# A change to a kernel

A Trainium2 kernel in raw Bass. Each change is traced through the code before it is run; then its result is given, and at the end why.

## The inputs

The reference program's inputs, by name, type and shape:

~~~text
L0_attn_inputs: float32 [32, 256, 128]
L0_attn_Wq: float32 [128, 64]
L0_attn_Wk: float32 [128, 64]
L0_attn_Wg1: float32 [128, 16]
L0_attn_Wg2: float32 [16, 64]
L0_attn_Wv: float32 [128, 128]
L0_attn_Wg: float32 [128, 128]
L0_attn_bg: float32 [128]
L0_attn_Wo: float32 [128, 128]
L0_ffn_gate_w: float32 [8, 128]
L0_ffn_w1: float32 [8, 128, 512]
L0_ffn_w2: float32 [8, 512, 128]
~~~

## The kernel

This version passes the check below. Parts that the changes do not touch are left out, as marked.

~~~python
from contextlib import ExitStack
import concourse.bass as bass
import numpy as np
from concourse import mybir
F32 = mybir.dt.float32
F32R = mybir.dt.float32r
BF16 = mybir.dt.bfloat16
I32 = mybir.dt.int32
U32 = mybir.dt.uint32
ALU = mybir.AluOpType
ACT = mybir.ActivationFunctionType
AX = mybir.AxisListType
P = 128
D = 128
H, DK, DV = 16, 4, 8
HK = H * DK
NB, L = 32, 256
TOKENS = NB * L
E, F = 8, 512
# ... lines 20 to 22 left out
UNIT = 512
TL = UNIT // P
UNITS = TOKENS // UNIT
XB = 4
G = 4
TS = 256
ST = TS // P
TILES = (2 * TOKENS - E) // TS + E
REGION = TOKENS + TS
RB = 4
DUMP = E * REGION
ROW = D + 3
F_DEST, F_EXPERT, F_DIFF = D, D + 1, D + 2
NOWHERE = 1.0e6
CG = 4
TT = TOKENS // P
GROUPS = TT // CG
RC = 8
class Step:
    def __init__(self, i, c, m=2):
        self.i, self.c, self.m = i, c, m
    def __add__(self, k):
        return Step(self.i, self.c + k, self.m)
    def __sub__(self, k):
        return Step(self.i, self.c - k, self.m)
    @property
    def n(self):
        return self.i * self.m + self.c
    def of(self, k):
        return self.c % k
    def turns(self, k):
        return self.i * (self.m // k) + self.c // k
    @property
    def par(self):
        return self.of(2)
    @property
    def half(self):
        return self.turns(2)
def wait(eng, sem, value):
    if isinstance(value, int) and value <= 0:
        return
    eng.wait_ge(sem, value)
def steps(eng, first, loop_from, loop_to, last, m, body):
    loop_to -= (loop_to - loop_from) % m
    for s in range(first, loop_from):
        body(Step(s // m, s % m, m), s)
    with eng.Fori(loop_from // m, loop_to // m) as i:
        for c in range(m):
            body(Step(i, c, m), None)
    for s in range(loop_to, last + 1):
# ... lines 73 to 80 stand in the diff
            return ctx.enter_context(nc.sbuf_tensor(name, shape, dt))
        def sb_twice(name, rounded, shape):
            with nc.sbuf_tensor(name, shape, F32) as first:
                pass
            return first, sb(rounded, shape, F32R)
        def sem(name):
            return ctx.enter_context(nc.semaphore(name))
        rows = nc.dram_tensor("expert_rows", (DUMP + TS, ROW), F32).ap()
        ybuf = nc.dram_tensor("expert_out", (2 * TOKENS, D), F32).ap()
# ... lines 90 to 106 stand in the diff
        tri_b = sb("tri_b", [P, 2, P], BF16)
        WK, WQ, WG, WD, WV = range(5)
        wx = sb("wx", [P, WV + G, P])
        wxp = sb("wxp", [P, 2, WV + G, P], F32R)
        wg1t = sb("wg1t", [16, P])
        wg2 = sb("wg2", [16, HK])
        eps = sb("eps", [P, 2])
# ... lines 114 to 120 stand in the diff
        soft = sb("soft", [P, UNIT])
        dec = sb("dec", [P, 2, UNIT])
        kv = sb("kv", [P, G, UNIT])
        state, state_r = sb_twice("state", "state_r", [P, 2, G, UNIT])
        gate = sb("gate", [P, 2, UNIT])
# ... lines 126 to 129 left out
        on = sb("on", [P, 2, UNIT])
        go = sb("go", [P, UNIT])
        st6 = sb("st6", [P, TL, 6])
        mv = sb("mv", [P, TL, 2])
# ... lines 134 to 142 stand in the diff
        mask = sb("mask", [P, 2, TL + 1, E], BF16)
        sbase = sb("sbase", [P, TL, E])
# ... lines 145 to 151 stand in the diff
        padi = sb("padi", [P, E], I32)
        cnti = sb("cnti", [P, E], I32)
        cnts = sb("cnts", [P, E], I32)
# ... lines 155 to 173 left out
        y0 = state[:].rearrange("p u g (t d) -> p (u g) t d", d=D)
        y1 = w1s[:].rearrange("p r (t d) -> p r t d", d=D)
        cs6 = sb("cs6", [P, CG, 6])
# ... lines 177 to 180 left out
        const_in = sem("const_in")
        expert_in = sem("expert_in")
        dump_in = sem("dump_in")
        x_in = [sem(f"x_in{k}") for k in range(XB)]
        setup_pool = sem("setup_pool")
        setup_dve, late_dve = sem("setup_dve"), sem("late_dve")
# ... lines 187 to 193 stand in the diff
            sem(s) for s in ("abs_sb", "sexp_sb", "sln_sb", "lsd_sb", "dec_sb", "gate_sb"))
        kv_sb, scan_sb, qst_sb = sem("kv_sb"), sem("scan_sb"), sem("qst_sb")
        o_ps, osq_sb, hss_sb, hln_sb, hrs_sb, on_sb = (
            sem(s) for s in ("o_ps", "osq_sb", "hss_sb", "hln_sb", "hrs_sb", "on_sb"))
        on_t, go_sb, wo_ps = sem("on_t"), sem("go_sb"), sem("wo_ps")
# ... lines 199 to 209 stand in the diff
        bx_ps, bx_sb, bw_sb = sem("bx_ps"), sem("bx_sb"), sem("bw_sb")
        h_ps, h_sb, yo_ps, yo_sb = (sem(s) for s in ("h_ps", "h_sb", "yo_ps", "yo_sb"))
        fth_sb, fchain, field_read = sem("fth_sb"), sem("fchain"), sem("field_read")
        returned = [sem(f"returned{k}") for k in range(RB)]
        y_in = [sem(f"y_in{k}") for k in range(RC)]
        ya_ps, yr_sb, cchain, cln_sb, crs_sb, csh_sb, co_sb, cl_sb = (
            sem(s) for s in ("ya_ps", "yr_sb", "cchain", "cln_sb", "crs_sb", "csh_sb", "co_sb", "cl_sb"))
# ... lines 217 to 223 stand in the diff
            eng.sem_inc(pool_passed if eng is nc.gpsimd else dve_passed, 1)
        @block.sync
        def _(sp):
            def load_x(s, k):
# ... lines 228 to 235 stand in the diff
            for k in range(1, XB):
                load_x(Step(0, k, XB), k)
            sp.dma_start(w1s[:], w1.rearrange("e d f -> d e f")).then_inc(expert_in, 16)
            for e in range(E):
                sp.dma_start(w2s[:, e], w2[e].rearrange("(t p) d -> p t d", p=P)).then_inc(expert_in, 16)
            sp.wait_ge(setup_pool, 4)
            sp.dma_start(rows[DUMP:DUMP + TS, :].rearrange("(p t) d -> p t d", p=P), padrow[:]).then_inc(dump_in, 16)
            steps(sp, XB, XB, UNITS, UNITS - 1, XB, load_x)
            sp.wait_ge(pad_sb, 1)
            for e in range(E):
# ... lines 246 to 253 stand in the diff
            def load_rows(s, k):
                if not has(k, 0, TILES):
                    return
                wait(sp, bx_ps, s.n - RB + 1)
                wait(sp, field_read, s.n - RB + 1)
                at = sp.value_load(row_i[0:1, bass.ds(s.n, 1)], min_val=0, max_val=DUMP)
                sp.dma_start(xl[:, s.of(RB)], rows[bass.ds(at, TS), :].rearrange("(p t) d -> p t d", p=P)
                             ).then_inc(rows_in[s.of(RB)], 16)
            steps(sp, 0, 4, TILES, TILES - 1, RB, load_rows)
            for r, q in enumerate(returned):
                sp.wait_ge(q, len(range(r, TILES, RB)) * ST * 16)
            yv = ybuf.rearrange("(c p t) d -> c p (t d)", c=2, p=P)
            def load_y(s):
                if s < GROUPS:
                    wait(sp, ya_ps if s > RC else yr_sb, max(s - RC, 1) if s >= RC else 0)
                    for c, buf in enumerate((y0, y1)):
                        sp.dma_start(buf[:, s % RC].rearrange("p t d -> p (t d)"),
                                     yv[c, :, s * CG * D:(s + 1) * CG * D]).then_inc(y_in[s % RC], 16)
# ... lines 272 to 278 stand in the diff
                load_y(s + RC)
                store(s)
            sp.wait_ge(stored, GROUPS * 16)
        @block.gpsimd
        def _(pool):
            nc.gpsimd.memset(padrow[:, :, 0:D], 0.0).then_inc(setup_pool, 1)
            nc.gpsimd.memset(padrow[:, :, F_DIFF:ROW], 0.0).then_inc(setup_pool, 1)
            nc.gpsimd.memset(padrow[:, :, F_DEST:F_DEST + 1], NOWHERE).then_inc(setup_pool, 1)
# ... lines 287 to 310 stand in the diff
                s = s - 2
                pool.wait_ge(yo_sb, (s.n + 1) * ST)
                settle(pool)
                for t in range(ST):
                    pool.indirect_dma_start(
                        out=ybuf, out_offset=bass.IndirectOffsetOnAxis(ap=fdst[:, s.of(RB), t:t + 1], axis=0),
                        in_=yo[:, s.of(RB), t, :], in_offset=None, bounds_check=2 * TOKENS - 1,
# ... lines 318 to 324 stand in the diff
        @block.scalar
        def _(act):
            nc.scalar.preload_act_table_set("natural_log_exp_and_others")
# ... lines 328 to 336 stand in the diff
                act.wait_ge(d_ps, s.n + 1)
                wait(act, dec_sb, s.n)
                nc.scalar.activation(soft[:], dbank, ACT.Abs).then_inc(abs_sb, 1)
            def softplus(s, k):
# ... lines 341 to 343 left out
                nc.scalar.activation(soft[:], soft[:], ACT.Exp, scale=-1.0).then_inc(sexp_sb, 1)
                act.wait_ge(sexp_sb, s.n + 1)
                nc.scalar.activation(soft[:], soft[:], ACT.Ln, bias=1.0).then_inc(sln_sb, 1)
# ... lines 347 to 380 left out
            def head_root(s, k):
                if has(k, 0, UNITS):
                    act.wait_ge(hss_sb, s.n + 1)
                    wait(act, on_sb, s.n)
                    root(hss[:], hln[:], hrs[:], eps[:, 1:2], hln_sb, hrs_sb, s.n)
            def layer_root(s, k):
                if has(k, 0, UNITS):
                    act.wait_ge(lchain, (s.n + 1) * 8)
                    wait(act, y_sb, s.n * TL)
                    root(mv[:, :, 1], lln[:], lrs[:], eps[:, 0:1], lln_sb, lrs_sb, s.n)
            def layer_apply(s, k):
# ... lines 392 to 442 stand in the diff
                if k == UNITS:
                    split_lead()
                softplus(s + 1, kn)
                layer_root(s - 1, k1)
            steps(act, *SA, body)
# ... lines 448 to 457 left out
            def weigh(s, k):
# ... lines 459 to 464 left out
                for t in range(ST):
                    nc.scalar.activation(yo[:, s.of(RB), t, :], ps[:, 5 + s.par, t * D:(t + 1) * D], ACT.Copy,
                                         scale=fw[:, s.of(RB), t:t + 1]).then_inc(yo_sb, 1)
# ... lines 468 to 479 left out
            def final_root(s):
                if s < GROUPS:
                    act.wait_ge(cchain, (s + 1) * (2 * CG))
                    wait(act, cl_sb, s - 1)
                    root(cmv[:, s % 2, :, 1], cln[:], crs[:, s % 2], eps[:, 0:1], cln_sb, crs_sb, s)
            def final_apply(s):
                if not 0 <= s < GROUPS:
# ... lines 487 to 493 stand in the diff
                final_root(s)
                final_apply(s - 1)
        @block.tensor
        def _(pe):
            pe.wait_ge(const_in, 16 * len(CONSTS))
            def turn(bank, src, tiles, done):
# ... lines 500 to 510 stand in the diff
                    if done is k_ps and m == 2:
                        pe.wait_ge(xrest_sb, s.n + 1)
                    mm = nc.tensor.matmul(bank, wxp[:, a, w, :], xt[:, s.par, b], start=(m == 0), stop=(m == 2))
                mm.then_inc(done, 1)
            def keys(s, k):
                if has(k, 0, UNITS):
                    pe.wait_ge(xt_sb, s.n + 1)
                    wait(pe, kv_sb, s.n * G)
# ... lines 519 to 531 left out
            def values(s, k, g):
                if has(k, 0, UNITS):
                    free = (k_sb, lsd_sb, q_sb, kv_sb)[g]
                    pe.wait_ge(free, s.n * G + 1 if g == 3 else s.n + 1)
                    project(s, vbank[g], WV + g, v_ps)
            def heads(s, k):
                if not has(k, 0, UNITS):
# ... lines 539 to 544 stand in the diff
                                              cen[:, g, :], start=(g == 0), stop=(g == G - 1))
                mm.then_inc(o_ps, 1)
# ... lines 547 to 587 stand in the diff
                    nc.tensor.matmul(pbank[:, t * E:], tri_b[:, 1, :], m[:, 0:(TL - t) * E],
                                     start=False, stop=False)
                for t in range(TL):
                    mm = nc.tensor.matmul(pbank[:, t * E:(t + 1) * E], tri_b[:, 1, :], m[:, TL * E:],
                                          start=False, stop=(t == TL - 1))
                mm.then_inc(pos_ps, 1)
# ... lines 594 to 620 stand in the diff
            steps(pe, 0, XB, UNITS - 2, UNITS + 1, XB, body)
            pe.wait_ge(carry_sb, UNITS + 1)
            nc.tensor.matmul(obank[:, 0:E], tri_b[:, 1, :], mask[:, UNITS % 2, TL, :], start=True, stop=True
                             ).then_inc(cnt_ps, 1)
            def turn_rows(s, k):
                if has(k, 0, TILES):
                    pe.wait_ge(rows_in[s.of(RB)], (s.turns(RB) + 1) * 16)
                    wait(pe, bx_sb, (s.n - 1) * 2)
                    turn(ps[:, 4 + 3 * s.par, :], lambda t: xl[:, s.of(RB), t, 0:D], ST, bx_ps)
            def hidden(s, k):
# ... lines 631 to 635 left out
                for f in range(FT):
                    for m, (a, b) in enumerate(PARTS):
                        mm = nc.tensor.matmul(ps[:, 2 * s.par + f // 2, (f % 2) * TS:(f % 2 + 1) * TS],
# ... lines 639 to 642 left out
            def outputs(s, k):
# ... lines 644 to 648 left out
                for t in range(ST):
                    for f in range(FT):
                        mm = nc.tensor.matmul(
# ... lines 652 to 657 left out
            def bodyb(s, k):
                k1, k2, kn = (None,) * 3 if k is None else (k - 1, k - 2, k + 1)
# ... lines 660 to 673 left out
        def _(dve):
# ... lines 675 to 690 left out
            dve.wait_ge(setup_dve, 7 + G)
            v.tensor_tensor(wxp[:, 1, 0:WV], wx[:, 0:WV], wxp[:, 0, 0:WV].bitcast(F32), ALU.subtract
                            ).then_inc(setup_dve, 1)
            def log_sigmoid_d(s, k):
                if has(k, 0, UNITS):
                    dve.wait_ge(sln_sb, s.n + 1)
                    v.scalar_tensor_tensor(out=soft[:], in0=dbank, scalar=0.0, in1=soft[:], op0=ALU.min,
                                           op1=ALU.subtract).then_inc(lsd_sb, 1)
# ... lines 699 to 705 stand in the diff
                    dve.wait_ge(w1hi_sb, n + 1)
                    v.tensor_tensor(w1lo[:, e:e + 2, :], w1s[:, e:e + 2, :], w1hi[:, e:e + 2, :].bitcast(F32),
                                    ALU.subtract).then_inc(w1lo_sb, 1)
            def keys_values(s, k, g):
                if has(k, 0, UNITS):
                    if g == 0:
                        dve.wait_ge(k_sb, s.n + 1)
                    dve.wait_ge(v_ps, s.n * G + g + 1)
                    wait(dve, scan_sb, (s.n - 1) * G + g + 1)
# ... lines 715 to 735 left out
            def head_apply(s, k):
                if has(k, 0, UNITS):
                    dve.wait_ge(hrs_sb, s.n + 1)
                    wait(dve, on_t, s.n - 1)
                    v.scalar_tensor_tensor(out=on[:, s.par].rearrange("p (h e) -> p h e", e=DV),
                                           in0=obank.rearrange("p (h e) -> p h e", e=DV), scalar=DV ** 0.5,
                                           in1=hrs[:].unsqueeze(2).to_broadcast([P, TL * H, DV]),
                                           op0=ALU.mult, op1=ALU.mult).then_inc(on_sb, 1)
            def apply_gate(s, k):
                if has(k, 0, UNITS):
                    dve.wait_ge(on_t, s.n + 1)
                    dve.wait_ge(gate_sb, s.n + 1)
                    wait(dve, wo_ps, s.n)
                    v.tensor_tensor(go[:], tbank, gate[:, s.par], ALU.mult).then_inc(go_sb, 1)
            def layer_stats(s, k):
                if not has(k, 0, UNITS):
# ... lines 752 to 758 stand in the diff
                    v.bn_aggr(mv[:, t, :], st6[:, t, :]).then_inc(lchain, 1)
            def layer_shift(s, k):
                if has(k, 0, UNITS):
                    dve.wait_ge(lrs_sb, s.n + 1)
                    wait(dve, y_sb, s.n * TL)
                    v.scalar_tensor_tensor(out=lsh[:], in0=mv[:, :, 0], scalar=-1.0, in1=lrs[:],
                                           op0=ALU.mult, op1=ALU.mult).then_inc(lsh_sb, 1)
# ... lines 766 to 775 stand in the diff
                dve.wait_ge(rchain, s.n * 9 + TL)
# ... lines 777 to 786 stand in the diff
                dve.wait_ge(rchain, s.n * 9 + 8)
# ... lines 788 to 793 stand in the diff
                dve.wait_ge(rchain, (s.n + 1) * 9)
                v.tensor_tensor(mask[:, s.par, 0:TL], oneh[:, :, 0, :], oneh[:, :, 1, :], ALU.add).then_inc(mask_sb, 1)
            def mask_sums(s, k):
                if not has(k, 0, UNITS):
                    return
                dve.wait_ge(mask_sb, s.n + 1)
                dve.wait_ge(carry_sb, s.n + 1)
                wait(dve, pos_ps, s.n)
                with nc.allow_low_precision(reason="counts up to TT are exact"):
                    v.tensor_reduce(mask[:, 1 - s.par, TL, :], mask[:, s.par].rearrange("p t e -> p e t"), AX.X,
                                    ALU.add).then_inc(carry_sb, 1)
            def slots(s, k):
                if not has(k, 0, UNITS):
                    return
                dve.wait_ge(pos_ps, s.n + 1)
                v.tensor_tensor(sbase[:], pbank.rearrange("p (t e) -> p t e", e=E),
                                iota_e[:, 1:2, :].to_broadcast([P, TL, E]), ALU.add).then_inc(schain, 1)
                dve.wait_ge(schain, s.n * 2 + 1)
                v.tensor_tensor(sprod[:], oneh[:], sbase[:].unsqueeze(2).to_broadcast([P, TL, 2, E]), ALU.mult
# ... lines 813 to 858 stand in the diff
            def link(ins):
                n[0] += 1
                ins.then_inc(tchain, 1)
                dve.wait_ge(tchain, n[0])
            def over_t(a):
                return a.unsqueeze(1).to_broadcast([P, TILES, E])
            def over_e(a):
                return a.unsqueeze(2).to_broadcast([P, TILES, E])
            dve.wait_ge(cnt_ps, 1)
            v.tensor_tensor(padi[:], obank[:, 0:E], iota_e[:, 1, :], ALU.add).then_inc(pad_sb, 1)
            link(v.tensor_scalar(cnti[:], obank[:, 0:E], float(TS - 1), None, ALU.add))
            link(v.tensor_scalar(cnts[:], cnti[:], TS.bit_length() - 1, None, ALU.arith_shift_right))
            link(v.tensor_copy(ntf[:], cnts[:]))
            link(v.tensor_tensor_scan(tend[:], iota_e[:, 2, :], ntf[:], 0.0, ALU.mult, ALU.add))
            link(v.scalar_tensor_tensor(out=tstep[:], in0=ntf[:], scalar=-float(TS), in1=iota_e[:, 3, :],
                                        op0=ALU.mult, op1=ALU.add))
            link(v.tensor_tensor(tge[:], over_e(iot[:]), over_t(tend[:]), ALU.is_ge))
            link(v.tensor_tensor(tgs[:], tge[:], over_t(tstep[:]), ALU.mult))
            v.tensor_reduce(texp[:], tge[:], AX.X, ALU.add).then_inc(tchain, 1)
# ... lines 878 to 922 left out
            def bodyb(s, k):
                kn = None if k is None else k + 1
                split_rows(s + 1, kn)
                copy_weights(s + 1, kn)
                fields(s, k)
            steps(dve, *SB, bodyb)
# ... lines 929 to 943 stand in the diff
                dve.wait_ge(yr_sb, s + 1)
# ... lines 945 to 951 stand in the diff
                dve.wait_ge(cchain, s * (2 * CG) + CG)
                wait(dve, csh_sb, s - 1)
                settle(dve)
                for t in range(CG):
                    v.bn_aggr(cmv[:, s % 2, t, :], cs6[:, t, :]).then_inc(cchain, 1)
# ... lines 957 to 969 left out
_OUT = (P, TT, D)
def kernel(L0_attn_inputs, L0_attn_Wq, L0_attn_Wk, L0_attn_Wg1, L0_attn_Wg2, L0_attn_Wv, L0_attn_Wg, L0_attn_bg,
           L0_attn_Wo, L0_ffn_gate_w, L0_ffn_w1, L0_ffn_w2):
    import concourse.bacc as _bacc
# ... lines 974 to 980 stand in the diff
    }
    head_of_row = np.tile(np.repeat(np.arange(H), DK), 2)
    j_of_row = np.repeat(np.arange(2), HK)
    head_of_col, dv_of_col = np.repeat(np.arange(H), DV), np.tile(np.arange(DV), H)
    same_head = head_of_row[:, None, None] == head_of_col[None, None, :]
    same_dv = (2 * np.arange(G)[None, :, None] + j_of_row[:, None, None]) == dv_of_col[None, None, :]
    center = (same_head * (same_dv - 1.0 / DV)).astype(f32)
    triangle = np.stack([np.triu(np.ones((P, P), f32), 1), np.ones((P, P), f32)], 1)
    steps_ = np.where(np.arange(E) < E - 1, REGION, 2 * DUMP)
    numbers = np.broadcast_to(np.stack([np.arange(E), np.arange(E) * REGION, np.ones(E), steps_]).astype(f32),
                              (P, 4, E))
    def beside(widths, *parts):
        parts = [np.asarray(a).reshape(P, n) for a, n in zip(parts, widths.values(), strict=True)]
        return np.ascontiguousarray(np.concatenate(parts, 1))
# ... lines 995 to 1003 stand in the diff
    out = nc.dram_tensor("out", _OUT, F32, kind="ExternalOutput").ap()
    build(nc, out=out, **aps)
    r = _run(nc, [arrays], core_ids=[0])
    return r.results[0]["out"].transpose(1, 0, 2).reshape(np.asarray(L0_attn_inputs).shape)
~~~

## The check

Each version is built for the chip and then run in the instruction-level simulator with its race detector on. The run must end, and the outputs must be finite and agree with the reference within bounds. A version can fail by a data race, a semaphore race, a deadlock, NaN or inf, wrong values, a read of memory that it has not written, or a refusal by the build. The simulator fills memory that was never written with NaN and refuses most reads of bytes that still belong to an earlier tile.

## Change 1, to the kernel above

~~~diff
--- before.py
+++ after.py
@@ -73,8 +73,9 @@
         body(Step(s // m, s % m, m), s)
 def has(s, k, count):
     return s is None or 0 <= s - k < count
-SETUP = {"ident": P, "Wg1": 16, "Wv": D, "bg": 1}
-OTHERS = {"center": G * P, "tri": 2 * P, "numbers": 4 * E, "Wo": D, "gate_w": E}
+DE = D + E
+SETUP = {"ident": P, "gate_w": E, "Wg1": 16, "Wv": D, "bg": 1}
+OTHERS = {"center": G * P, "tri": 2 * P, "numbers": 4 * E, "WoT": D, "Wo": D, "Wo_gate": E}
 def build(nc, x, projections, setup, others, Wg2, w1, w2, out):
     with ExitStack() as ctx:
         def sb(name, shape, dt=F32):
@@ -90,17 +91,20 @@
         ps = ctx.enter_context(nc.psum_tensor("ps", [P, 8, 512], F32))
         kbank, dbank, zbank, qbank = (ps[:, b, :] for b in range(4))
         vbank = (kbank, dbank, qbank, kbank)
-        tbank, obank, wbank = ps[:, 4, :], ps[:, 5, :], ps[:, 6, :]
-        lbank = ps[:, 7, 0:TL * E]
-        pbank = ps[:, 7, 64:64 + TL * E]
+        tbank, obank = ps[:, 4, :], ps[:, 5, :]
+        wrows = [ps[:, 6 + t // 2, t % 2 * DE:(t % 2 + 1) * DE] for t in range(TL)]
+        wbank, lbank = [w[:, 0:D] for w in wrows], [w[:, D:DE] for w in wrows]
+        pbank = obank[:, 0:TL * E]
         def columns(name, widths):
             whole, parts, at = sb(name, [P, sum(widths.values())]), [], 0
             for width in widths.values():
                 parts.append(whole[:, at:at + width])
                 at += width
             return whole, parts
-        setup_c, (idn, wg1, wv_c, bgc) = columns("setup_c", SETUP)
-        others_c, (cen, tri_f, iota_e, wo, gw) = columns("others_c", OTHERS)
+        setup_c, (idn, gw, wg1, wv_c, bgc) = columns("setup_c", SETUP)
+        others_c, (cen, tri_f, iota_e, wot, wo, wogw) = columns("others_c", OTHERS)
+        idn_gw = setup_c[:, 0:DE]
+        wo_wogw = others_c[:, sum(OTHERS.values()) - DE:]
         wv = wv_c.rearrange("p (g j h) -> p g j h", g=G, j=2)
         cen = cen.rearrange("p (g d) -> p g d", g=G)
         iota_e = iota_e.rearrange("p (n e) -> p n e", e=E)
@@ -114,7 +118,7 @@
         w1s, w1lo = sb_twice("w1s", "w1lo", [P, E, F])
         w1hi = sb("w1hi", [P, E, F], F32R)
         w2s = sb("w2s", [P, E, FT, D])
-        xs = sb("xs", [P, XB, TL, D])
+        xs = sb("xs", [P, XB, UNIT])
         xt = sb("xt", [P, 2, 2, UNIT], F32R)
         ks = sb("ks", [P, 2, UNIT])
         qs = sb("qs", [P, 2, UNIT])
@@ -134,9 +138,8 @@
         lln = sb("lln", [P, TL])
         lrs = sb("lrs", [P, TL])
         lsh = sb("lsh", [P, TL])
-        ys = sb("ys", [P, 2, TL, ROW])
-        yres = sb("yres", [P, TT, D])
-        yt = sb("yt", [P, UNIT])
+        yres = sb("yres", [P, TT, ROW])
+        diff = sb("diff", [P, TL])
         m8 = sb("m8", [P, TL, 8])
         i8 = sb("i8", [P, TL, 8], U32)
         oneh = sb("oneh", [P, TL, 2, E])
@@ -145,7 +148,6 @@
         sprod = sb("sprod", [P, TL, 2, E])
         slot = sb("slot", [P, 2, TL * 2], I32)
         dest_i = sb("dest_i", [P, TT], I32)
-        dest = sb("dest", [P, TT])
         padrow = sb("padrow", [P, ST, ROW])
         iot_i = sb("iot_i", [P, TILES], I32)
         iot = sb("iot", [P, TILES])
@@ -187,7 +189,7 @@
         pool_passed, dve_passed = sem("pool_passed"), sem("dve_passed")
         wg1t_ps = sem("wg1t_ps")
         wdec_ps = sem("wdec_ps")
-        xt_ps, xt_sb, xrest_sb = sem("xt_ps"), sem("xt_sb"), sem("xrest_sb")
+        xt_sb, xrest_sb = sem("xt_sb"), sem("xrest_sb")
         k_ps, d_ps, q_ps, z_ps, v_ps = (sem(s) for s in ("k_ps", "d_ps", "q_ps", "z_ps", "v_ps"))
         k_sb, q_sb = sem("k_sb"), sem("q_sb")
         abs_sb, sexp_sb, sln_sb, lsd_sb, dec_sb, gate_sb = (
@@ -199,11 +201,12 @@
         lchain, lln_sb, lrs_sb, lsh_sb, y_sb = (
             sem(s) for s in ("lchain", "lln_sb", "lrs_sb", "lsh_sb", "y_sb"))
         w1hi_sb, w1lo_sb = sem("w1hi_sb"), sem("w1lo_sb")
-        y_t, yt_sb, lg_ps, yres_sb = sem("y_t"), sem("yt_sb"), sem("lg_ps"), sem("yres_sb")
+        gw_ps, gw_sb, wogw_ps, diff_sb = (
+            sem(s) for s in ("gw_ps", "gw_sb", "wogw_ps", "diff_sb"))
         rchain, mask_sb = sem("rchain"), sem("mask_sb")
         carry_sb, pos_ps, schain, slot_sb, field_sb, ef_sb, dest_sb = (
             sem(s) for s in ("carry_sb", "pos_ps", "schain", "slot_sb", "field_sb", "ef_sb", "dest_sb"))
-        scattered = [sem("scattered0"), sem("scattered1")]
+        scattered = sem("scattered")
         cnt_ps, tchain, pad_sb, table_sb, padded = (
             sem(s) for s in ("cnt_ps", "tchain", "pad_sb", "table_sb", "padded"))
         rows_in = [sem(f"rows_in{k}") for k in range(RB)]
@@ -217,7 +220,7 @@
         ysum_sb, stored = sem("ysum_sb"), sem("stored")
         CONSTS = [(setup_c[:], setup), (wg2[:], Wg2), (wx[:, WK:WG + 1, :], projections), (others_c[:], others)]
         SET_UP = 8 + G
-        SA = (0, 4, UNITS - 2, UNITS + 1, 2)
+        SA = (0, XB, UNITS - 2, UNITS + 1, XB)
         SB = (0, 4, TILES - 1, TILES + 1, RB)
         block = ctx.enter_context(nc.Block())
         def settle(eng):
@@ -228,8 +231,7 @@
                 if not has(k, 0, UNITS):
                     return
                 wait(sp, wo_ps, s.n - XB + 1)
-                sp.dma_start(xs[:, s.of(XB)], x[bass.ds(s.n, 1)].rearrange("u p t d -> (u p) t d")
-                             ).then_inc(x_in[s.of(XB)], 16)
+                sp.dma_start(xs[:, s.of(XB)], x[bass.ds(s.n, 1)].rearrange("u p n -> (u p) n")).then_inc(x_in[s.of(XB)], 16)
             load_x(Step(0, 0, XB), 0)
             for dst, src in CONSTS:
                 sp.dma_start(dst, src).then_inc(const_in, 16)
@@ -246,8 +248,7 @@
                 at = sp.value_load(padi[0:1, e:e + 1], min_val=0, max_val=DUMP - TS)
                 sp.dma_start(rows[bass.ds(at, TS), :].rearrange("(p t) d -> p t d", p=P),
                              padrow[:]).then_inc(padded, 16)
-            for q in scattered:
-                sp.wait_ge(q, UNITS // 2 * TL * 2 * 16)
+            sp.wait_ge(scattered, UNITS * TL * 2 * 16)
             sp.wait_ge(padded, 16 * E)
             sp.wait_ge(dump_in, 16)
             sp.wait_ge(table_sb, 2)
@@ -272,7 +273,7 @@
             def store(s):
                 sp.wait_ge(co_sb, (s + 1) * (CG - 1))
                 sp.wait_ge(cl_sb, s + 1)
-                sp.dma_start(out[:, s * CG:(s + 1) * CG, :], yres[:, s * CG:(s + 1) * CG, :]).then_inc(stored, 16)
+                sp.dma_start(out[:, s * CG:(s + 1) * CG, :], yres[:, s * CG:(s + 1) * CG, 0:D]).then_inc(stored, 16)
             for s in range(RC):
                 load_y(s)
             for s in range(GROUPS):
@@ -287,24 +288,21 @@
             nc.gpsimd.memset(padrow[:, :, F_EXPERT:F_EXPERT + 1], -1.0).then_inc(setup_pool, 1)
             nc.gpsimd.iota(iot_i[:], [[1, TILES]], base=0, channel_multiplier=0).then_inc(setup_pool, 1)
             nc.gpsimd.iota(dest_i[:], [[1, TT]], base=TOKENS // 2, channel_multiplier=TT).then_inc(setup_pool, 1)
-            def scatter(s, k):
-                if not has(k, 0, UNITS):
-                    return
-                pool.wait_ge(y_sb, (s.n + 1) * TL)
-                pool.wait_ge(field_sb, s.n + 1)
-                pool.wait_ge(ef_sb, s.n + 1)
-                pool.wait_ge(dest_sb, s.n + 1)
-                pool.wait_ge(slot_sb, s.n + 1)
+            def scatter(s):
+                pool.wait_ge(y_sb, (s + 1) * TL)
+                pool.wait_ge(field_sb, s + 1)
+                pool.wait_ge(ef_sb, s + 1)
+                pool.wait_ge(dest_sb, 1)
+                pool.wait_ge(slot_sb, s + 1)
                 settle(pool)
                 for t in range(TL):
                     for c in range(2):
                         m = 2 * t + c
                         pool.indirect_dma_start(
-                            out=rows, out_offset=bass.IndirectOffsetOnAxis(ap=slot[:, s.par, m:m + 1], axis=0),
-                            in_=ys[:, s.par, t, :], in_offset=None).then_inc(scattered[s.par], 16)
-            def body(s, k):
-                scatter(s - 2, None if k is None else k - 2)
-            steps(pool, *SA, body)
+                            out=rows, out_offset=bass.IndirectOffsetOnAxis(ap=slot[:, s % 2, m:m + 1], axis=0),
+                            in_=yres[:, s * TL + t, :], in_offset=None).then_inc(scattered, 16)
+            for s in range(UNITS):
+                scatter(s)
             def give_back(s, k):
                 if not has(k, 2, TILES):
                     return
@@ -318,7 +316,7 @@
                         oob_is_err=False).then_inc(returned[s.of(RB)], 16)
             steps(pool, *SB, give_back)
             for s in range(GROUPS):
-                last = yres[:, s * CG + CG - 1, :]
+                last = yres[:, s * CG + CG - 1, 0:D]
                 pool.wait_ge(csh_sb, s + 1)
                 nc.gpsimd.tensor_scalar(last, last, crs[:, s % 2, CG - 1:CG], csh[:, s % 2, CG - 1:CG],
                                         ALU.mult, ALU.add).then_inc(cl_sb, 1)
@@ -328,9 +326,9 @@
             act.wait_ge(const_in, 16 * len(CONSTS))
             def copy_xt(s, k):
                 if has(k, 0, UNITS):
-                    act.wait_ge(xt_ps, s.n + 1)
+                    act.wait_ge(x_in[s.of(XB)], (s.turns(XB) + 1) * 16)
                     wait(act, v_ps, (s.n - 1) * G)
-                    nc.scalar.activation(xt[:, s.par, 0], tbank, ACT.Copy).then_inc(xt_sb, 1)
+                    nc.scalar.activation(xt[:, s.par, 0], xs[:, s.of(XB)], ACT.Copy).then_inc(xt_sb, 1)
             def softplus_in(s, k):
                 if not has(k, 0, UNITS):
                     return
@@ -392,51 +390,33 @@
                 if not has(k, 0, UNITS):
                     return
                 act.wait_ge(lsh_sb, s.n + 1)
-                if k is None or k >= 2:
-                    act.wait_ge(scattered[s.par], s.half * (TL * 2 * 16))
-                    act.wait_ge(yres_sb, s.n - 1)
-                    act.wait_ge(y_t, s.n - 1)
                 for t in range(TL):
-                    nc.scalar.activation(ys[:, s.par, t, 0:D], wbank[:, t * D:(t + 1) * D], ACT.Identity,
-                                         bias=lsh[:, t:t + 1], scale=lrs[:, t:t + 1]).then_inc(y_sb, 1)
+                    nc.scalar.activation(yres[:, bass.ds(s.n * TL + t, 1), 0:D].rearrange("p a d -> p (a d)"),
+                                         wbank[t], ACT.Identity, bias=lsh[:, t:t + 1], scale=lrs[:, t:t + 1]
+                                         ).then_inc(y_sb, 1)
             def split_lead():
                 act.wait_ge(expert_in, 16 * (1 + E))
                 for e in range(0, E, 2):
                     nc.scalar.activation(w1hi[:, e:e + 2, :], w1s[:, e:e + 2, :], ACT.Copy).then_inc(w1hi_sb, 1)
-            def copy_yt(s, k):
-                if has(k, 0, UNITS):
-                    act.wait_ge(y_t, s.n + 1)
-                    wait(act, lg_ps, s.n)
-                    nc.scalar.activation(yt[:], tbank, ACT.Copy).then_inc(yt_sb, 1)
-            def keep_y(s, k):
-                if has(k, 0, UNITS):
-                    act.wait_ge(y_sb, (s.n + 1) * TL)
-                    nc.scalar.activation(yres[:, bass.ds(s.n * TL, TL), :], ys[:, s.par, :, 0:D],
-                                         ACT.Copy).then_inc(yres_sb, 1)
             def row_fields(s, k):
                 if not has(k, 0, UNITS):
                     return
                 act.wait_ge(rchain, s.n * 9 + 8)
-                if k is None or k >= 2:
-                    act.wait_ge(scattered[s.par], s.half * (TL * 2 * 16))
-                nc.scalar.activation(ys[:, s.par, :, F_DEST], dest[:, bass.ds(s.n * TL, TL)], ACT.Copy
-                                     ).then_inc(dest_sb, 1)
-                nc.scalar.activation(ys[:, s.par, :, F_EXPERT], i8[:, :, 0], ACT.Copy).then_inc(ef_sb, 1)
-            copy_xt(Step(0, 0), 0)
+                nc.scalar.activation(yres[:, bass.ds(s.n * TL, TL), F_EXPERT], i8[:, :, 0], ACT.Copy
+                                     ).then_inc(ef_sb, 1)
+            copy_xt(Step(0, 0, XB), 0)
             act.wait_ge(setup_dve, SET_UP)
             for stage in (copy_k, softplus_in, copy_q, softplus):
-                stage(Step(0, 0), 0)
+                stage(Step(0, 0, XB), 0)
             def body(s, k):
                 k1, k2, kn = (None,) * 3 if k is None else (k - 1, k - 2, k + 1)
                 decay_exp(s, k)
                 layer_apply(s - 2, k2)
                 square(s - 1, k1)
-                copy_yt(s - 2, k2)
                 head_root(s - 1, k1)
                 copy_xt(s + 1, kn)
                 gates(s, k)
                 copy_k(s + 1, kn)
-                keep_y(s - 2, k2)
                 softplus_in(s + 1, kn)
                 copy_q(s + 1, kn)
                 row_fields(s - 2, k2)
@@ -487,7 +467,7 @@
                     return
                 act.wait_ge(csh_sb, s + 1)
                 for t in range(CG - 1):
-                    row = yres[:, s * CG + t, :]
+                    row = yres[:, s * CG + t, 0:D]
                     nc.scalar.activation(row, row, ACT.Identity, bias=csh[:, s % 2, t:t + 1],
                                          scale=crs[:, s % 2, t:t + 1]).then_inc(co_sb, 1)
             for s in range(GROUPS + 1):
@@ -500,11 +480,6 @@
                 for t in range(tiles):
                     mm = nc.tensor.transpose(bank[:, t * P:(t + 1) * P], src(t), idn)
                 mm.then_inc(done, 1)
-            def turn_x(s, k):
-                if has(k, 0, UNITS):
-                    pe.wait_ge(x_in[s.of(XB)], (s.turns(XB) + 1) * 16)
-                    wait(pe, yt_sb, s.n - 2)
-                    turn(tbank, lambda t: xs[:, s.of(XB), t, :], TL, xt_ps)
             PARTS = ((0, 0), (1, 0), (0, 1))
             def project(s, bank, w, done):
                 for m, (a, b) in enumerate(PARTS):
@@ -539,6 +514,8 @@
                     return
                 pe.wait_ge(qst_sb, (s.n + 1) * G)
                 wait(pe, on_sb, s.n)
+                if k is None or k >= 2:
+                    pe.wait_ge(schain, (s.n - 2) * 2 + 1)
                 for t in range(TL):
                     for g in range(G):
                         mm = nc.tensor.matmul(obank[:, t * P:(t + 1) * P], state[:, s.par, g, t * P:(t + 1) * P],
@@ -547,41 +524,29 @@
             def turn_o(s, k):
                 if has(k, 0, UNITS):
                     pe.wait_ge(on_sb, s.n + 1)
-                    wait(pe, yt_sb, s.n)
-                    wait(pe, xrest_sb, s.n + 3 if k is None else min(s.n + 3, UNITS))
+                    wait(pe, go_sb, s.n)
                     turn(tbank, lambda t: on[:, s.par, t * P:(t + 1) * P], TL, on_t)
             def residual(s, k):
                 if has(k, 0, UNITS):
                     wait(pe, y_sb, s.n * TL)
-                    nc.tensor.matmul(wbank, idn, xs[:, s.of(XB)].rearrange("p t d -> p (t d)"),
-                                     start=True, stop=False)
+                    wait(pe, rchain, s.n * 9)
+                    for t in range(TL):
+                        nc.tensor.matmul(wrows[t], xs[:, s.of(XB), t * P:(t + 1) * P], idn_gw,
+                                         start=(t % 2 == 0), stop=False, skip_group_check=True)
             def project_o(s, k):
                 if not has(k, 0, UNITS):
                     return
                 pe.wait_ge(go_sb, s.n + 1)
                 for t in range(TL):
-                    mm = nc.tensor.matmul(wbank[:, t * P:(t + 1) * P], go[:, t * P:(t + 1) * P], wo,
-                                          start=False, stop=(t == TL - 1))
+                    mm = nc.tensor.matmul(wrows[t], go[:, t * P:(t + 1) * P], wo_wogw,
+                                          start=False, stop=(t % 2 == 1), skip_group_check=True)
                 mm.then_inc(wo_ps, 1)
-            def turn_y(s, k):
-                if has(k, 0, UNITS):
-                    pe.wait_ge(y_sb, (s.n + 1) * TL)
-                    pe.wait_ge(go_sb, s.n + 1)
-                    turn(tbank, lambda t: ys[:, s.par, t, 0:D], TL, y_t)
-            def logits(s, k):
-                if not has(k, 0, UNITS):
-                    return
-                pe.wait_ge(yt_sb, s.n + 1)
-                wait(pe, schain, s.n * 2)
-                for t in range(TL):
-                    mm = nc.tensor.matmul(lbank[:, t * E:(t + 1) * E], yt[:, t * P:(t + 1) * P], gw,
-                                          start=True, stop=True)
-                mm.then_inc(lg_ps, 1)
             def positions(s, k):
                 if not has(k, 0, UNITS):
                     return
                 pe.wait_ge(mask_sb, s.n + 1)
                 wait(pe, carry_sb, s.n + 1)
+                pe.wait_ge(on_sb, s.n + 2 if k is None else min(s.n + 2, UNITS))
                 m = mask[:, s.par].rearrange("p t e -> p (t e)")
                 nc.tensor.matmul(pbank, tri_b[:, 0, :], m[:, 0:TL * E], start=True, stop=False)
                 for t in range(1, TL):
@@ -594,27 +559,27 @@
             nc.tensor.transpose(tbank[0:16, 0:P], wg1, idn).then_inc(wg1t_ps, 1)
             pe.wait_ge(setup_dve, 1)
             nc.tensor.matmul(obank[:, 0:HK], wg1t[:], wg2[:], start=True, stop=True).then_inc(wdec_ps, 1)
-            turn_x(Step(0, 0, XB), 0)
+            nc.tensor.matmul(ps[:, 6, 0:E], tri_f[:, P:2 * P], gw, start=True, stop=True).then_inc(gw_ps, 1)
             pe.wait_ge(setup_dve, SET_UP)
             for stage in (keys, decays, gate_inputs, queries):
                 stage(Step(0, 0, XB), 0)
             pe.wait_ge(setup_dve, SET_UP + 1)
             values(Step(0, 0, XB), 0, 0)
+            pe.wait_ge(gw_sb, 1)
+            nc.tensor.matmul(ps[:, 7, 0:E], wot, gw, start=True, stop=True).then_inc(wogw_ps, 1)
+            pe.wait_ge(gw_sb, 2)
             def body(s, k):
                 k1, k2, kn = (None,) * 3 if k is None else (k - 1, k - 2, k + 1)
                 values(s, k, 1)
-                turn_y(s - 2, k2)
                 values(s, k, 2)
                 values(s, k, 3)
-                turn_x(s + 1, kn)
-                logits(s - 2, k2)
-                residual(s - 1, k1)
                 keys(s + 1, kn)
                 turn_o(s - 1, k1)
+                positions(s - 2, k2)
                 decays(s + 1, kn)
                 gate_inputs(s + 1, kn)
                 queries(s + 1, kn)
-                positions(s - 2, k2)
+                residual(s - 1, k1)
                 project_o(s - 1, k1)
                 values(s + 1, kn, 0)
                 heads(s, k)
@@ -699,7 +664,7 @@
             def split_x(s, k):
                 if has(k, 0, UNITS):
                     dve.wait_ge(xt_sb, s.n + 1)
-                    v.tensor_tensor(xt[:, s.par, 1], tbank, xt[:, s.par, 0].bitcast(F32), ALU.subtract
+                    v.tensor_tensor(xt[:, s.par, 1], xs[:, s.of(XB)], xt[:, s.par, 0].bitcast(F32), ALU.subtract
                                     ).then_inc(xrest_sb, 1)
             def split_rest():
                 for n, e in enumerate(range(0, E, 2)):
@@ -752,7 +717,7 @@
                     return
                 dve.wait_ge(wo_ps, s.n + 1)
                 for t in range(TL):
-                    v.bn_stats(st6[:, t, :], wbank[:, t * D:(t + 1) * D]).then_inc(lchain, 1)
+                    v.bn_stats(st6[:, t, :], wbank[t]).then_inc(lchain, 1)
                 dve.wait_ge(lchain, s.n * 8 + TL)
                 settle(dve)
                 for t in range(TL):
@@ -766,10 +731,11 @@
             def top_logits(s, k):
                 if not has(k, 0, UNITS):
                     return
-                dve.wait_ge(lg_ps, s.n + 1)
+                dve.wait_ge(wo_ps, s.n + 1)
+                wait(dve, diff_sb, s.n)
                 settle(dve)
                 for t in range(TL):
-                    v.max(m8[:, t, :], lbank[:, t * E:(t + 1) * E]).then_inc(rchain, 1)
+                    v.max(m8[:, t, :], lbank[t]).then_inc(rchain, 1)
             def top_experts(s, k):
                 if not has(k, 0, UNITS):
                     return
@@ -777,10 +743,8 @@
                 wait(dve, ef_sb, s.n)
                 settle(dve)
                 for t in range(TL):
-                    v.max_index(i8[:, t, :], m8[:, t, :], lbank[:, t * E:(t + 1) * E]).then_inc(rchain, 1)
-                if k is None or k >= 2:
-                    dve.wait_ge(scattered[s.par], s.half * (TL * 2 * 16))
-                v.tensor_tensor(ys[:, s.par, :, F_DIFF], m8[:, :, 1], m8[:, :, 0], ALU.subtract).then_inc(field_sb, 1)
+                    v.max_index(i8[:, t, :], m8[:, t, :], lbank[t]).then_inc(rchain, 1)
+                v.tensor_tensor(diff[:], m8[:, :, 1], m8[:, :, 0], ALU.subtract).then_inc(diff_sb, 1)
             def one_hots(s, k):
                 if not has(k, 0, UNITS):
                     return
@@ -788,6 +752,12 @@
                 v.tensor_tensor(oneh[:], iota_e[:, 0:1, :].unsqueeze(1).to_broadcast([P, TL, 2, E]),
                                 i8[:, :, 0:2].unsqueeze(3).to_broadcast([P, TL, 2, E]),
                                 ALU.is_equal).then_inc(rchain, 1)
+            def row_diff(s, k):
+                if has(k, 0, UNITS):
+                    dve.wait_ge(diff_sb, s.n + 1)
+                    dve.wait_ge(lrs_sb, s.n + 1)
+                    v.tensor_tensor(yres[:, bass.ds(s.n * TL, TL), F_DIFF], diff[:], lrs[:], ALU.mult
+                                    ).then_inc(field_sb, 1)
             def masks(s, k):
                 if not has(k, 0, UNITS):
                     return
@@ -813,46 +783,52 @@
                                 ).then_inc(schain, 1)
                 dve.wait_ge(schain, s.n * 2 + 2)
                 if k is None or k >= 2:
-                    dve.wait_ge(scattered[s.par], s.half * (TL * 2 * 16))
+                    dve.wait_ge(scattered, (s.n - 1) * (TL * 2 * 16))
                 with nc.allow_low_precision(reason="whole numbers"):
                     v.tensor_reduce(slot[:, s.par], sprod[:].rearrange("p t c e -> p (t c) e"), AX.X, ALU.add
                                     ).then_inc(slot_sb, 1)
-            split_x(Step(0, 0), 0)
+            split_x(Step(0, 0, XB), 0)
+            dve.wait_ge(gw_ps, 1)
+            v.scalar_tensor_tensor(out=gw, in0=ps[:, 6, 0:E], scalar=-1.0 / D, in1=gw, op0=ALU.mult, op1=ALU.add
+                                   ).then_inc(gw_sb, 1)
             v.tensor_tensor(wxp[:, 1, WV:], wx[:, WV:], wxp[:, 0, WV:].bitcast(F32), ALU.subtract
                             ).then_inc(setup_dve, 1)
             v.memset(mask[:, 0, TL, :], 0.0).then_inc(carry_sb, 1)
             v.tensor_copy(tri_b[:].rearrange("p a q -> p (a q)"), tri_f).then_inc(late_dve, 1)
             dve.wait_ge(setup_pool, 6)
             v.tensor_copy(iot[:], iot_i[:]).then_inc(late_dve, 1)
-            v.tensor_copy(dest[:], dest_i[:]).then_inc(late_dve, 1)
+            v.tensor_copy(yres[:, :, F_DEST], dest_i[:]).then_inc(dest_sb, 1)
+            dve.wait_ge(wogw_ps, 1)
+            v.tensor_copy(wogw, ps[:, 7, 0:E]).then_inc(gw_sb, 1)
             def body(s, k):
                 k1, k2, kn = (None,) * 3 if k is None else (k - 1, k - 2, k + 1)
                 log_sigmoid_d(s, k)
                 layer_shift(s - 2, k2)
                 keys_values(s, k, 0)
                 scan(s, k, 0)
+                top_logits(s - 2, k2)
                 keys_values(s, k, 1)
                 product(s, k, 0)
                 head_sum(s - 1, k1)
+                top_experts(s - 2, k2)
                 keys_values(s, k, 2)
                 scan(s, k, 1)
+                one_hots(s - 2, k2)
                 keys_values(s, k, 3)
+                row_diff(s - 2, k2)
                 product(s, k, 1)
                 split_x(s + 1, kn)
                 if k == UNITS + 1:
                     split_rest()
-                top_logits(s - 2, k2)
+                masks(s - 2, k2)
                 head_apply(s - 1, k1)
-                top_experts(s - 2, k2)
                 scan(s, k, 2)
-                one_hots(s - 2, k2)
+                mask_sums(s - 2, k2)
                 product(s, k, 2)
                 scan(s, k, 3)
-                masks(s - 2, k2)
                 apply_gate(s - 1, k1)
+                slots(s - 2, k2)
                 product(s, k, 3)
-                mask_sums(s - 2, k2)
-                slots(s - 2, k2)
                 layer_stats(s - 1, k1)
             steps(dve, *SA, body)
             n = [0]
@@ -929,15 +905,15 @@
             def final_add(s):
                 if s >= GROUPS:
                     return
-                group = yres[:, s * CG:(s + 1) * CG, :].rearrange("p t d -> p (t d)")
+                group = yres[:, s * CG:(s + 1) * CG, 0:D]
                 if s == 0:
                     dve.wait_ge(y_in[0], 32)
                     v.tensor_tensor(y0[:, 0], y0[:, 0], y1[:, 0], ALU.add).then_inc(ysum_sb, 1)
                     dve.wait_ge(ysum_sb, 1)
-                    v.tensor_tensor(group, group, y0[:, 0].rearrange("p t d -> p (t d)"), ALU.add).then_inc(yr_sb, 1)
+                    v.tensor_tensor(group, group, y0[:, 0], ALU.add).then_inc(yr_sb, 1)
                 else:
                     dve.wait_ge(ya_ps, s)
-                    v.tensor_tensor(group, ps[:, s % 4, :], group, ALU.add).then_inc(yr_sb, 1)
+                    v.tensor_tensor(group, ps[:, s % 4, :].rearrange("p (t d) -> p t d", d=D), group, ALU.add).then_inc(yr_sb, 1)
             def final_stats(s):
                 if not 0 <= s < GROUPS:
                     return
@@ -945,7 +921,7 @@
                 wait(dve, cchain, s * (2 * CG))
                 settle(dve)
                 for t in range(CG):
-                    v.bn_stats(cs6[:, t, :], yres[:, s * CG + t, :]).then_inc(cchain, 1)
+                    v.bn_stats(cs6[:, t, :], yres[:, s * CG + t, 0:D]).then_inc(cchain, 1)
             def final_aggr(s):
                 if not 0 <= s < GROUPS:
                     return
@@ -974,7 +950,7 @@
     from concourse.bass_utils import run_bass_kernel_spmd as _run
     f32 = np.float32
     arrays = {
-        "x": np.ascontiguousarray(np.asarray(L0_attn_inputs).reshape(UNITS, TL, P, D).transpose(0, 2, 1, 3)),
+        "x": np.ascontiguousarray(np.asarray(L0_attn_inputs).reshape(UNITS, UNIT, D).transpose(0, 2, 1)),
         "Wg2": np.ascontiguousarray(L0_attn_Wg2),
         "w1": np.ascontiguousarray(L0_ffn_w1),
         "w2": np.ascontiguousarray(L0_ffn_w2),
@@ -995,9 +971,9 @@
     Wk, Wq = np.asarray(L0_attn_Wk), np.asarray(L0_attn_Wq)
     arrays["projections"] = np.ascontiguousarray(np.stack(
         [np.concatenate([Wk, Wk], 1), np.concatenate([Wq, Wq], 1), np.asarray(L0_attn_Wg)], 1))
-    arrays["setup"] = beside(SETUP, np.eye(P, dtype=f32), L0_attn_Wg1,
+    arrays["setup"] = beside(SETUP, np.eye(P, dtype=f32), np.asarray(L0_ffn_gate_w).T, L0_attn_Wg1,
                              np.asarray(L0_attn_Wv).reshape(D, H, G, 2).transpose(0, 2, 3, 1), L0_attn_bg)
-    arrays["others"] = beside(OTHERS, center, triangle, numbers, L0_attn_Wo, np.asarray(L0_ffn_gate_w).T)
+    arrays["others"] = beside(OTHERS, center, triangle, numbers, np.asarray(L0_attn_Wo).T, L0_attn_Wo, np.zeros((P, E), f32))
     nc = _bacc.Bacc("TRN2", target_bir_lowering=False, num_devices=1)
     aps = {n: nc.dram_tensor(n, a.shape, mybir.dt.from_np(a.dtype), kind="ExternalInput").ap()
            for n, a in arrays.items()}
~~~

### Trace

1. Hunks, in order.
- Constants: `gate_w` moves beside `ident`; `WoT` and `Wo_gate` are new.
- PSUM: `wrows[t]` is 136 columns, with t=0,1 in bank 6 and t=2,3 in bank 7. `wbank` and `lbank` are slices of it. `pbank` moves from bank 7 to bank 5, inside `obank`.
- `xs` becomes [P,XB,UNIT]. `ys`, `yt` and `dest` go, `yres` gets ROW columns, and `diff` is new.
- Semaphores: `xt_ps`, `y_t`, `yt_sb`, `lg_ps` and `yres_sb` go. `gw_ps`, `gw_sb`, `wogw_ps` and `diff_sb` come. `scattered` shrinks from two to one.
- SP: x load shape, total wait on `scattered`, store of `0:D`.
- Pool: `scatter` is unrolled and reads `yres`.
- ACT: `copy_xt` reads `xs`, `layer_apply` writes `yres`, `copy_yt` and `keep_y` go.
- PE: `turn_x`, `turn_y` and `logits` go. `residual` goes per t, and `project_o` writes `wrows[t]`. `positions` and `heads` get waits.
- DVE: `gw` and `wogw` setup, `top_logits` waits on `wo_ps`, `row_diff` is new, the body is reordered, and `slots` waits on the single semaphore.
- Final stage and host: `0:D` slices, x transposed on the host.

2. Layout and algebra. `idn_gw = setup_c[:, 0:DE]` covers ident (128) and gate_w (8). The last 136 columns of `others_c` are Wo and Wo_gate. x arrives as [D, token], so `xs.T @ [I|gw]` gives x and x·gw. `wot` as lhsT gives Wo @ gw. Subtracting the column mean of gw replaces the layer mean, and the positive rstd does not change the ranking. `row_diff` multiplies the difference by `lrs`. The values agree.

3. Setup order. PE issues the ones matmul to bank 6 (`gw_ps`) before it waits for SET_UP. DVE waits `gw_ps` 1, rewrites `gw` and raises `gw_sb` to 1. PE then multiplies into bank 7, DVE copies to `wogw`, and `gw_sb` reaches 2. `pe.wait_ge(gw_sb, 2)` stands before the body, so the first `residual` and `project_o` see `gw` and `wogw` written.

4. Are the accumulation flags sound with two rows per bank? t=0 starts bank 6 and clears its bits. t=1 has start=False on clear bits and overwrites. t=2 and 3 do the same in bank 7. `project_o` then adds. The Trainium skill's PSUM page states this per bank and quadrant, so the idiom holds. 272 columns fit in 512.

5. Reuse of banks 6 and 7. `residual(n)` waits `y_sb` ≥ 4n and `rchain` ≥ 9n. Those cover `layer_apply`, `max`, `max_index` and the one-hots of unit n-1. `bn_stats` is earlier in the same chain. Writes are ordered after reads.
Are ACT and DVE reads of these banks kept apart? `layer_apply` waits `lsh_sb`, and `top_logits` waits `wo_ps` and follows `layer_shift` on DVE. Nothing orders ACT's read of `wbank[t]` against DVE's read of `lbank[t]`, in the same bank. The PSUM page says that even two reads collide on hardware. Whether the detector treats two reads as a fault is not shown, so this is a possible fault of kind B.

6. `pbank` inside `obank`, in the loop. `positions(n)` waits `on_sb` ≥ n+2, so `head_apply(n+1)` has finished with bank 5. `heads(s)` waits `schain` ≥ (s-2)*2+1, after the slots read of unit s-2. In the body PE runs `positions(s-2)` before `heads(s)`. DVE runs `masks`, `head_apply`, `mask_sums`, `apply_gate`, then `slots`. No cycle appears. `positions` needs head_apply(s-1), which needs `on_t` ≥ s-2, from a `turn_o` already issued.

7. After the loop, PE waits only `carry_sb` ≥ UNITS+1 = 17 and writes `obank[:, 0:E]` with start=True. `carry_sb` gets 1 from setup plus 16 from `mask_sums`, so 17 comes with `mask_sums(15)`. DVE runs `slots(15)` after that and reads `pbank`, now `obank[:, 0:32]`. The matmul waits for no `schain`, and body k=17 has no active `heads` that would wait. A PE write and a DVE read of the same columns are unordered, at the very end of the attention stage. Formerly `pbank` was in bank 7. This is a true data race.

8. `yres` and `xs`. `xs` slot reuse waits `wo_ps` ≥ n-XB+1. `project_o` follows `residual` on PE, and `copy_xt` and `split_x` precede the values that feed it, so the buffer is finished with. `scatter(s)` waits `y_sb`, `field_sb`, `ef_sb`, `dest_sb` and `slot_sb`, which cover all 131 columns. Each unit has its own `yres` rows, so no reuse wait is needed before the final stage, which follows the total `scattered` wait on SP through the row loads.

9. `diff`. `top_logits(n)` waits `diff_sb` ≥ n before changing `m8`. `row_diff(n-1)` precedes it on the DVE queue. The next write of `diff` follows the wait of `top_experts` on `rchain`, which counts `max` instructions issued after that read, and `lrs` is protected by the later root's wait on `y_sb`; the rest of that chain is in the printed waits.

10. `slot`, two halves. DVE rewrites `slot[:, s.par]` after `dve.wait_ge(scattered, (s.n - 1) * (TL * 2 * 16))`. TL*2*16 = 4*2*16 = 128. For unit 2 the wait is ≥ 128, meant to say that the eight scatters of unit 0 have ended.
Can other increments meet it? `scatter(1)` waits for `slot_sb` ≥ 2 and other products of unit 1, and for no value of `scattered`. Its eight DMAs raise the same semaphore. DVE has already finished `slots(1)` when it reaches `slots(2)`, so 256 increments can be on their way.
Suppose 15 engines have posted for nine DMAs (135) and one for none. The wait passes while a scatter of unit 0 still has to read its offsets or finish. A middle trip, unit 9, waits 1024 with unit 8's 128 also in flight. The last, unit 15, waits 1792 with unit 14's in flight.

11. Does one Pool queue close this? The DMA page says each of 16 engines posts its own +1, that two in-flight DMAs sharing a semaphore can fill each other's count, and that there must be one semaphore per in-flight slot. The old pair did this: unit n+2 of the same parity could not be issued before `slots` had passed, so 128·half was exact. The other ring buffers (`x_in`, `rows_in`, `returned`, `y_in`) keep one semaphore per slot. No printed line replaces that separation.

12. SP's wait for 16*128 = 2048 is a total and is exact. Only the DVE wait is ambiguous.

13. Weighing. Two faults stand on printed lines. The shared `scattered` count is met first, at unit 2, and recurs on each later unit. The `obank` overwrite at the end of the units is also unordered, but comes later. The bank read against read is less certain to be reported. The forecast is a semaphore race on `scattered`, with the bank 5 data race as the alternative if DMAs of one queue are treated as ordered.

Verdict before the run: it fails with a semaphore race (chance of passing: 7 in 100).

### Result

The version failed with a data race.

~~~text
PsumBankConflict: PSUM bank conflict (core 0): DVE READ(ps) and the earlier Activation READ(ps) both use PSUM bank 6, partitions 0-31, and nothing orders them: the earlier instruction is Activation instruction #30 and engine DVE is only synchronized with Activation instructions through #28.
Prior Instruction I-1235 : ACT Activation out=[dt.float32@yres_set+131:[[8384, 128], [1, 128]]] in=[dt.float32@ps_set+3208:[[4096, 128], [1, 128]], dt.float32@lsh_set+1:[[4, 128], [1, 1]], dt.float32@lrs_set+1:[[4, 128], [1, 1]], 0] func=ActivationFunctionType.Identity  update:S[y_sb]++1
Current Instruction I-4247 : DVE Max out=[dt.float32@m8_set:[[32, 128], [1, 8]]] in=[dt.float32@ps_set+3200:[[4096, 128], [1, 8]]]  update:S[rchain]++1
~~~

## Trying a fix

Step 5 found it: the prior Activation's 3208 is `wbank[1]`, the current Max's 3200 is `lbank[0]`, both bank 6; #28 falls short of #30. `top_logits` needs `y_sb` for its unit. Step 7's bank 5 overlap needs `schain` before the closing matmul.

~~~diff
--- before.py
+++ after.py
@@ -586,4 +586,5 @@
             steps(pe, 0, XB, UNITS - 2, UNITS + 1, XB, body)
             pe.wait_ge(carry_sb, UNITS + 1)
+            pe.wait_ge(schain, (UNITS - 1) * 2 + 1)
             nc.tensor.matmul(obank[:, 0:E], tri_b[:, 1, :], mask[:, UNITS % 2, TL, :], start=True, stop=True
                              ).then_inc(cnt_ps, 1)
@@ -734,4 +735,5 @@
                 dve.wait_ge(wo_ps, s.n + 1)
                 wait(dve, diff_sb, s.n)
+                dve.wait_ge(y_sb, (s.n + 1) * TL)
                 settle(dve)
                 for t in range(TL):
~~~

Four `y_sb` increments per unit put all `layer_apply` reads before both `max` and `max_index`. `layer_shift` stands earlier on DVE, so ACT can reach them and no cycle appears. `schain` 31 is the last `pbank` read, which needs nothing from the closing matmul. The main risk is the second fault, the shared `scattered` count of step 10, which is left alone and may now be reported at unit 2. Chance of passing: 52 in 100.

The patched version failed with a semaphore race.

~~~text
SemaphoreRace: DVE (I-4576) waits for semaphore $161 scattered >= 128, which can be met by Pool (I-547) (incremented it to 16), Pool (I-550) (incremented it to 32), Pool (I-553) (incremented it to 48), Pool (I-556) (incremented it to 64), Pool (I-559) (incremented it to 80), Pool (I-562) (incremented it to 96), Pool (I-565) (incremented it to 112), Pool (I-568) (incremented it to 128) and also by Pool (I-577) (incremented it to 144), Pool (I-580) (incremented it to 160), Pool (I-583) (incremented it to 176), Pool (I-586) (incremented it to 192), Pool (I-589) (incremented it to 208), Pool (I-592) (incremented it to 224), Pool (I-595) (incremented it to 240), Pool (I-598) (incremented it to 256): on hardware the wait may pass after either.
~~~

### A second try, on top of the first

The bank 6 conflict is gone; the `scattered` fault of step 10, which it hid, now shows. DVE's wait for 128 is that of `slots(2)`: (2 - 1) * 4 * 2 * 16. The Pool instructions I-547 to I-568 are the eight scatters of unit 0, up to 128; I-577 to I-598 are those of unit 1, up to 256. `scatter(1)` waits for products of unit 1 only, so its increments follow neither the DVE wait nor unit 0's completions. Folding the pair `scattered[s.par]` into one semaphore set this off. A repair must order each unit's scatters after the counted increments of the units before it. Pool waiting for `s * 128` before unit s does so and keeps the single semaphore; restoring the pair would undo that part of the change. SP's total of 2048 counts every increment and needs nothing.

~~~diff
--- before.py
+++ after.py
@@ -295,4 +295,5 @@
                 pool.wait_ge(dest_sb, 1)
                 pool.wait_ge(slot_sb, s + 1)
+                wait(pool, scattered, s * (TL * 2 * 16))
                 settle(pool)
                 for t in range(TL):
~~~

At the DVE wait of unit n, (n - 1) * 128 is the full count of units 0 to n-2, and unit n-1's scatters now start only after that count. Unit n's scatters need `slot_sb`, which follows the DVE wait. The new wait depends only on DMAs already issued, so no cycle appears; unit 0 skips it. The remaining risk is a third fault in the final stage or in the values, not reached so far. Chance of passing: 83 in 100.

The patched version passed the check.

The pass confirms the three waits together on the check; the patched version was not run on a chip. The `scattered` wait cures the race and keeps one semaphore, but a unit's scatters can no longer overlap the previous unit's. The `y_sb` wait also keeps apart reads that lie in different banks, which need no order. The `schain` wait was not tested alone. "`scatter(1)` waits for products of unit 1 only" is false: `pool.wait_ge(dest_sb, 1)` waits for a setup product. "A repair must order each unit's scatters after the counted increments" says too much: ordering them after the DVE wait would also be sound, and so would a separate semaphore for each parity, as in the starting kernel.

## Why change 1 failed

Two rules decide. The first is in the Trainium skill's PSUM page: no two of the three engines that reach PSUM may access one bank and quadrant at once, reads against reads and disjoint columns included. In the starting kernel `wbank` was all of bank 6 and `lbank` lay in bank 7, read only by DVE. The fault is real on a chip: by that page, overlapping ScalarE and VectorE reads of one bank and quadrant raised `PSUM_COLLISION` and mostly returned wrong data.

The second rule is for a wait for at least a count: an increment that it did not count, and that can fill the count in place of one that it counted, is safe only when ordered after the wait or after the increments that it counted. The starting kernel's pair met this, since unit n+2 of a parity could be issued only after the DVE wait of that unit.

The trace in hindsight. Step 5 found the pair, then set it aside: "Whether the detector treats two reads as a fault is not shown". The PSUM page counts reads against reads as collisions, so an unordered pair in one bank and quadrant had to be weighed as a fault.

Step 13 then ranked `scattered` as "met first, at unit 2". Its `slots` wait is active only from unit 2, two bodies after `top_logits` of unit 0 meets `layer_apply` of unit 0. The printed body order showed this. Once that conflict was mended, the run reported the race that steps 10 and 11 describe.

Step 9 names the wrong guard for `lrs`. `y_sb` is raised by ScalarE and says nothing of DVE's read in `row_diff`. What orders that read before the next `layer_root` is its `act.wait_ge(lchain, (s.n + 1) * 8)`: `layer_stats(s - 1, k1)` follows `row_diff(s - 2, k2)` on the DVE queue. The conclusion stands.

Step 7 holds by the printed lines: `carry_sb` reaches 17 at `mask_sums(15)`, before `slots(15)` reads `pbank` inside `obank`. No run reported it, as the first run stopped earlier and the first try already added the `schain` wait; the patched version keeps that wait.

To carry over. When a change brings accesses of two of TensorE, ScalarE and VectorE into one PSUM bank and quadrant, find what orders each pair, reads against reads and disjoint columns included. Rank several faults by the first unit at which each can occur.
